# A change to a kernel

A Trainium2 kernel in raw Bass for eight cores. Each change is traced through the code before it is run; then its result is given, and at the end why.

## The inputs

From the reference program:

~~~python
kernel_name = 'mk_cond_seq_d1_seqx_r2_1c7d14'
~~~

The reference program's inputs, by name, type and shape, before any split over the cores:

~~~text
x: float32 [4, 1024, 512]
cond_1024: float32 [4, 512]
L0_cond_Wm: float32 [512, 3072]
L0_cond_bm: float32 [3072]
L0_cond_Lam_re: float32 [128]
L0_cond_Lam_im: float32 [128]
L0_cond_B_re: float32 [128, 512]
L0_cond_B_im: float32 [128, 512]
L0_cond_C_re: float32 [512, 128]
L0_cond_C_im: float32 [512, 128]
L0_cond_D_diag: float32 [512]
L0_cond_log_step: float32 [128]
L0_cond_Wc: float32 [512, 1024]
L0_cond_bc: float32 [1024]
L0_cond_W1: float32 [512, 2048]
L0_cond_b1: float32 [2048]
L0_cond_W2: float32 [2048, 512]
L0_cond_b2: float32 [512]
~~~

## The kernel

This version passes the check below. Parts that the changes do not touch are left out, as marked.

~~~python
from contextlib import ExitStack
import numpy as np
import concourse.bass as bass
from concourse import mybir
F32 = mybir.dt.float32
F32R = mybir.dt.float32r
I32 = mybir.dt.int32
ALU = mybir.AluOpType
ACT = mybir.ActivationFunctionType
P = 128
BATCH, LEN, D = 4, 1024, 512
CORES = 8
PER_SEQ = CORES // BATCH
TOK = LEN // PER_SEQ
TILES = TOK // P
HALVES = 2
HTOK = TOK // HALVES
HTILES = TILES // HALVES
STATES = 128
KD = D // P
HID = 4 * D
# ... lines 22 to 28 stand in the diff
EPS = 1e-5
A1, S1, GA, F1, A2, S2, SF, GF = range(8)
SOURCE = {A1: 1, S1: 0, GA: 2, F1: 4, A2: 6, S2: 7, SF: 3, GF: 5}
FF_MODS = (F1, A2, S2, SF)
LN_MODS = (A1, S1)
ON_TENSOR = (*LN_MODS, GA, *FF_MODS)
MODS = 8
STRIP = 32
SM_BIAS = 0
SM_B1 = SM_BIAS + MODS * KD
SM_D = SM_B1 + FT
SM_RE, SM_IM, SM_STEP, SM_SECOND = (SM_D + KD + i for i in range(4))
SM_UNIT = SM_SECOND + 1
SM_CONST = SM_UNIT + P
FINE = 16
COARSE = HTOK // FINE
# ... lines 45 to 51 left out
    parts = []
    for b in bits:
        m, e = np.frexp(value)
        part = float(np.ldexp(np.round(np.ldexp(m, b)), int(e) - b))
# ... lines 56 to 66 left out
SMALLS = SM_CONST + len(CONSTS)
def build(nc, x_in, prefix_in, cond_in, cond_row_in, small_in, mod_in, rows_in, b_in, c_in, w1_in, w2_in, out):
    with ExitStack() as ctx:
        def sb(name, shape, dt=F32, stack=ctx):
            return stack.enter_context(nc.sbuf_tensor(name, shape, dt))
        def sem(name):
            return ctx.enter_context(nc.semaphore(name))
        def overlaid(*tensors):
            with ExitStack() as stack:
                return [sb(*t, stack=stack) for t in tensors]
        w1_raw, w1_lo, w1_hi = [], [], []
# ... lines 78 to 90 left out
        mod_w, = overlaid(("mod_w", [P, MODS, KD * D]))
# ... lines 92 to 95 left out
        b_raw = sb("b_raw", [P, KD, 2, STATES])
        c_nat, = overlaid(("c_nat", [P, KD, 2, STATES]))
        u2 = sb("u2", [P, KD, HTOK])
        c_gated = sb("c_gated", [P, 2, D])
# ... lines 100 to 108 stand in the diff
        diag = sb("diag", [P, KD, P])
        row_b2 = sb("row_b2", [P, D])
        ff_row = sb("ff_row", [P, D])
        cond_row = sb("cond_row", [P, D])
        small = sb("small", [P, SMALLS])
        cond = sb("cond", [P, KD, STRIP])
        ff_rows = sb("ff_rows", [P, D])
        ones = sb("ones", [P, P])
        mcol = sb("mcol", [P, MODS * KD])
        par = sb("par", [P, MODS * KD])
        dcol = sb("dcol", [P, 2 * KD])
        stats = sb("stats", [P, 3 * TILES, 6])
        moments = sb("moments", [P, 3 * TILES, 2])
        rstd = sb("rstd", [P, 3 * TILES])
# ... lines 123 to 129 stand in the diff
        act_scratch = sb("act_scratch", [P, 1])
        bank = [ctx.enter_context(nc.psum_tensor(f"bank{m}", [P, TOK], F32)) for m in range(8)]
        small_loaded, cond_loaded, cond_row_loaded, b2_loaded = (
            sem(n) for n in ("small_loaded", "cond_loaded", "cond_row_loaded", "b2_loaded"))
# ... lines 134 to 145 stand in the diff
        y_stored = [sem(f"y_stored{n}") for n in range(len(PIECES))]
# ... lines 147 to 160 stand in the diff
        a1_ready, s1_ready, skip_ready, ff_par_ready = (
            sem(n) for n in ("a1_ready", "s1_ready", "skip_ready", "ff_par_ready"))
        c_scaled, c_turned, c_ready, v_ready = (sem(n) for n in ("c_scaled", "c_turned", "c_ready", "v_ready"))
        b_done, rotated_in = sem("b_done"), sem("rotated_in")
        pre_b_done, prefix_summed = sem("pre_b_done"), sem("prefix_summed")
        scanned, states_ready, minus_im_ready = sem("scanned"), sem("states_ready"), sem("minus_im_ready")
        c_done = sem("c_done")
        y_normed, y_turned, u2_copied, u2_hi_done, u2_lo_done = (
            sem(n) for n in ("y_normed", "y_turned", "u2_copied", "u2_hi_done", "u2_lo_done"))
        w1_hi_done, w1_split, w2_hi_done, w2_split = (
            sem(n) for n in ("w1_hi_done", "w1_split", "w2_hi_done", "w2_split"))
        hid_done, gelu_done, h_hi_done, h_lo_done, h_used = (
            sem(n) for n in ("hid_done", "gelu_done", "h_hi_done", "h_lo_done", "h_used"))
        ff_col_ready, ff_diag_ready, ff_row_done, ff_row_ready = (
            sem(n) for n in ("ff_col_ready", "ff_diag_ready", "ff_row_done", "ff_row_ready"))
        y_biased, acc_done, gated = sem("y_biased"), sem("acc_done"), sem("gated")
        def tile(i):
            return slice(i * P, (i + 1) * P)
        def half(h):
            return slice(h * HTOK, (h + 1) * HTOK)
        def param(c, k):
            return par[:, c * KD + k:c * KD + k + 1]
        def params(c):
            return par[:, c * KD:(c + 1) * KD]
        def mods(c):
            return mcol[:, c * KD:(c + 1) * KD]
        def const(i):
            return small[:, SM_CONST + i:SM_CONST + i + 1]
        def c(i):
            return col[:, i:i + 1]
        def coarse(i):
            return grid[:, i, 0:COARSE].unsqueeze(2).to_broadcast([P, COARSE, FINE])
        def fine(i):
            return grid[:, i, COARSE:RAMP].unsqueeze(1).to_broadcast([P, COARSE, FINE])
        def as_grid(o):
# ... lines 196 to 210 stand in the diff
            return bank[TILES + i]
        Y_BANK = (6, 2)
        def y_turn(i, k):
            at = (k % 2) * HTOK + (i % HTILES) * P
            return bank[Y_BANK[i // HTILES] + k // 2][:, at:at + P]
        def y_turned_chunk(h, k):
            return bank[Y_BANK[h] + k // 2][:, (k % 2) * HTOK:(k % 2 + 1) * HTOK]
        ACT_CHUNKS, DVE_CHUNKS = range(KD // 2), range(KD // 2, KD)
        def tokens(step):
            first, end, _ = SCHEDULE[step]
            return slice(first * P, end * P)
        def hidden(step):
            return bank[step % LAG][:, tokens(step)]
# ... lines 224 to 231 stand in the diff
        block = ctx.enter_context(nc.Block())
        @block.sync
        def _(sp):
            def load_mod(c):
                sp.dma_start(mod_w[:, c], mod_in[c]).then_inc(mod_loaded[c], 16)
            def load_w1(g):
                sp.dma_start(w1_raw[g][:], w1_in[g]).then_inc(w1_loaded[g], 16)
            def load_w2(g):
                part = slice(g * GROUP, (g + 1) * GROUP)
                sp.dma_start(w2_raw[:, part], w2_in[:, part]).then_inc(w2_loaded[g], 16)
            sp.dma_start(small[:], small_in).then_inc(small_loaded, 16)
            for i in range(TILES):
# ... lines 244 to 261 stand in the diff
            load_w2(2)
            sp.dma_start(cond_row[:], cond_row_in).then_inc(cond_row_loaded, 16)
            sp.wait_ge(b_done, 2 * HALVES)
            sp.dma_start(b_raw[:].rearrange("p k c s -> p (k c s)"), mod_in[GF, :, 0:2 * D]).then_inc(ff_gate_loaded[0], 16)
# ... lines 266 to 281 left out
        def _(pool):
            steps = [0]
            def side(ins):
                steps[0] += 1
                ins.then_inc(pool_step, 1)
            def then(ins):
                side(ins)
                pool.wait_ge(pool_step, steps[0])
            def ts(o, a, s1, s2=None, op0=ALU.mult, op1=ALU.add):
                then(nc.gpsimd.tensor_scalar(o, a, s1, s2, op0, ALU.bypass if s2 is None else op1))
            def tt(o, a, b, op):
                then(nc.gpsimd.tensor_tensor(o, a, b, op))
            def mul(o, a, b):
                return nc.gpsimd.tensor_tensor(o, a, b, ALU.mult)
            def add(o, a, b):
                return nc.gpsimd.tensor_tensor(o, a, b, ALU.add)
# ... lines 298 to 304 stand in the diff
            then(nc.gpsimd.tensor_copy(n, grid_i[:]))
            pool.wait_ge(small_loaded, 16)
            pool.wait_ge(dt_ready, 1)
            angle, turn = c(4), float(np.float32(1 / (2 * np.pi)))
# ... lines 309 to 318 left out
            ts(turns, n, c(5))
            ts(whole, whole, ROUND, None, ALU.subtract)
# ... lines 321 to 332 stand in the diff
            for f in range(W1_BEFORE_INPUT, GROUP):
                split_w1(f)
# ... lines 335 to 349 left out
        def _(pe):
            def product(dst, w_hi, w_lo, v_hi, v_lo, first, last):
                nc.tensor.matmul(dst, w_hi, v_hi, start=first, stop=False)
                nc.tensor.matmul(dst, w_hi, v_lo, start=False, stop=False)
                return nc.tensor.matmul(dst, w_lo, v_hi, start=False, stop=last)
            unit = small[:, SM_UNIT:SM_UNIT + P]
            def turn(dst, src, i, done):
                for k in range(KD):
                    last = nc.tensor.transpose(dst(k)[:, tile(i)], src[:, i, tile(k)], unit)
                last.then_inc(done, 1)
            def pre_b_product(c):
                for k in range(KD):
                    pe.wait_ge(pre_u_ready, k + 1)
# ... lines 363 to 388 stand in the diff
                last.then_inc(done, 1)
            def ff_modulations():
                for c in FF_MODS:
                    pe.wait_ge(mod_loaded[c], 16)
                for k in range(KD):
                    for j, c in enumerate(FF_MODS):
                        strip = slice(j * STRIP, (j + 1) * STRIP)
# ... lines 396 to 403 left out
            def wide_row(dst, done):
                for k in range(KD):
                    last = nc.tensor.matmul(dst[:, tile(k)], ones[:], diag[:, k], start=True, stop=True)
# ... lines 407 to 437 stand in the diff
                pe.wait_ge(c_scaled, k + 1)
# ... lines 439 to 445 stand in the diff
                if i == C_BANK - TILES:
                    pe.wait_ge(c_ready, 2)
# ... lines 448 to 462 left out
            def turn_y(i):
# ... lines 464 to 466 left out
                last.then_inc(y_turned, 1)
            for i in range(HTILES):
# ... lines 469 to 479 stand in the diff
                g, part = f // GROUP, tile(f % GROUP)
                if step >= LAG:
# ... lines 482 to 492 stand in the diff
                slot = step % LAG
                pe.wait_ge(h_lo_done, step + 1)
# ... lines 495 to 506 left out
                    last.then_inc(h_used, 1)
            for step in range(STEPS):
                w1_product(step)
                if step >= LAG:
                    w2_product(step - LAG)
                if step == C_SECOND_AT:
                    for i in range(HTILES, TILES):
                        skip_product(i)
                    for i in range(HTILES, TILES):
# ... lines 516 to 523 stand in the diff
                    pe.wait_ge(ones_set, 1)
                    pe.wait_ge(ff_diag_ready, 1)
# ... lines 526 to 529 left out
        def _(act):
            steps = [0]
            def then(ins):
                steps[0] += 1
                ins.then_inc(act_step, 1)
                act.wait_ge(act_step, steps[0])
            def copy(o, a):
                return nc.scalar.activation(o, a, ACT.Copy)
            def scaled(o, a, s):
                return nc.scalar.activation(o, a, ACT.Copy, scale=s)
            def affine(o, a, s, b):
                return nc.scalar.activation(o, a, ACT.Identity, scale=s, bias=b)
# ... lines 542 to 560 left out
            polynomial(c(22), RATE, 6, 0)
            exponential(RADIUS, c(21), c(22), col_i[:, 1:2]).then_inc(radius_ready, 1)
# ... lines 563 to 612 stand in the diff
                act.wait_ge(w2_loaded[f // GROUP], 16)
                copy(w2_hi[:, f], w2_raw[:, f]).then_inc(w2_hi_done, 1)
            def ff_input(h):
                act.wait_ge(ff_par_ready, 1)
# ... lines 617 to 627 stand in the diff
                split_w1(f)
            for f in range(W2_AHEAD):
                split_w2(f)
            ff_input(0)
            for step in range(STEPS):
                act.wait_ge(hid_done, step + 1)
                f = SCHEDULE[step][2]
                nc.scalar.activation(hidden(step), hidden(step), ACT.Gelu_apprx_tanh,
                                     bias=small[:, SM_B1 + f:SM_B1 + f + 1]).then_inc(gelu_done, 1)
# ... lines 637 to 655 left out
        def _(dve):
            steps = [0]
            def side(ins):
                steps[0] += 1
                ins.then_inc(dve_step, 1)
            def settle():
                dve.wait_ge(dve_step, steps[0])
            def then(ins):
                side(ins)
                settle()
            def tt(o, a, b, op):
                return nc.vector.tensor_tensor(o, a, b, op)
            def add(o, a, b):
                return tt(o, a, b, ALU.add)
            def sub(o, a, b):
                return tt(o, a, b, ALU.subtract)
            def mul(o, a, b):
                return tt(o, a, b, ALU.mult)
            def stt(o, a, s, b, op0, op1, **k):
                return nc.vector.scalar_tensor_tensor(o, a, s, b, op0, op1, **k)
            def ts(o, a, s1, s2, op0, op1):
                return nc.vector.tensor_scalar(o, a, s1, s2, op0, op1)
            def low(o, whole, hi):
                return sub(o, whole, hi.bitcast(F32))
# ... lines 680 to 706 left out
            def normalize(o, a, i, n):
                return ts(o[:, i], a[:, i], moments[:, n, 0:1], rstd[:, n:n + 1], ALU.subtract, ALU.mult)
            def ff_gate(k):
                dve.wait_ge(ff_gate_loaded[k // 2], 16)
                last = stt(ff_gate_w[k], ff_gate_w[k], 1.0, cond_row[:], ALU.mult, ALU.mult,
                           accum_out=mcol[:, GF * KD + k:GF * KD + k + 1])
# ... lines 713 to 715 left out
                    side(last)
            def bias(c):
# ... lines 718 to 724 stand in the diff
            then(ts(STEP, log_step, -87.0, 88.0, ALU.max, ALU.min))
            then(ts(k, STEP, float(np.float32(1 / np.log(2.0))), ROUND, ALU.mult, ALU.add))
# ... lines 727 to 751 left out
            pre = slice(TILES, 2 * TILES)
# ... lines 753 to 758 stand in the diff
            side(ts(cs, square, TWICE_COS_TERMS[-1], None, ALU.mult, ALU.bypass))
            side(ts(sn, square, SIN_TERMS[-1], None, ALU.mult, ALU.bypass))
            for n, cos_term in enumerate(TWICE_COS_TERMS[-2:0:-1]):
                dve.wait_ge(dve_step, steps[0] - 1)
                side(stt(cs, cs, cos_term, square, ALU.add, ALU.mult))
# ... lines 764 to 800 stand in the diff
            settle()
            rsqrt(own)
# ... lines 803 to 831 stand in the diff
            side(stt(pre_c[:, far], pre_c[:, near], SPAN_C, pre_c[:, far], ALU.mult, ALU.subtract))
            dve.wait_ge(dve_step, steps[0] - 1)
            stt(pre_s[:, far], pre_s[:, near], SPAN_C, pre_s[:, far], ALU.mult, ALU.add).then_inc(prefix_table_ready, 1)
            dve.wait_ge(prefix_table_ready, 1)
            settle()
            def st(i):
                return state[:, i:i + 1]
            for part in range(2):
                dve.wait_ge(pre_b_done, part + 1)
                for j, table in enumerate((pre_c, pre_s)):
# ... lines 842 to 874 stand in the diff
                    last = nc.vector.tensor_tensor_scan(scan, RADIUS.to_broadcast([P, HTOK]), scan, st(8 + 2 * h + j),
# ... lines 876 to 886 left out
            def real_states(h):
# ... lines 888 to 890 left out
                add(z[:, 2, part], z[:, 2, part], part_c[:]).then_inc(states_ready, 1)
            def minus_im_states(h):
                part = half(h)
# ... lines 894 to 900 stand in the diff
            minus_im_states(0)
# ... lines 902 to 913 left out
            def second_normalize(h):
                for i in range(h * HTILES, (h + 1) * HTILES):
                    normalize(x, y, i, 2 * TILES + i).then_inc(y_normed, 1)
            def ff_input(h):
# ... lines 918 to 932 stand in the diff
            second_moments(0)
# ... lines 934 to 963 left out
            for step in range(STEPS):
                dve.wait_ge(h_hi_done, step + 1)
                low(h_part(h_lo, step), hidden(step), h_part(h_hi, step)).then_inc(h_lo_done, 1)
# ... lines 967 to 978 stand in the diff
                if step == NORM_SECOND_AT + HTILES:
# ... lines 980 to 1027 left out
    small = [cols(bias_all[SOURCE[c]]) for c in range(MODS)]
# ... lines 1029 to 1031 left out
        b, part = divmod(core, PER_SEQ)
# ... lines 1033 to 1050 left out
~~~

## The check

Each version is built for the chip and then run in the instruction-level simulator with its race detector on. The run must end, and the outputs must be finite and agree with the reference within bounds. A version can fail by a data race, a semaphore race, a deadlock, NaN or inf, wrong values, a read of memory that it has not written, or a refusal by the build. The simulator fills memory that was never written with NaN and refuses most reads of bytes that still belong to an earlier tile. The race detector takes semaphore waits and drains, with what follows from them, as order. Queue order serves between TensorE's matmuls and transposes, except in the row-tile case below; on another engine it does not order a compute instruction's write after an earlier compute instruction's read, whatever the distance. It also counts as data races, when nothing orders them, two engines on one PSUM bank and 32-partition quadrant, reads included; two matmuls from different row tiles of one tiling mode into one bank and quadrant; and two Pool instructions in which different Q7 cores both read or both write the same 16 partitions, the cores being counted from each operand's start partition. A wait on an engine's compute instruction covers its earlier compute instructions. Most reads of SBUF or PSUM bytes last written under another tensor's name are refused, padding included.

## Change 1, to the kernel above

~~~diff
--- before.py
+++ after.py
@@ -22,7 +22,7 @@
 FT = HID // P
 GROUP = 4
 GROUPS = FT // GROUP
-ALONE = 13
+ALONE = 15
 SCHEDULE = [(0, HTILES if f < ALONE else TILES, f) for f in range(FT)] + [(HTILES, TILES, f) for f in range(ALONE)]
 STEPS = len(SCHEDULE)
 LAG = 2
@@ -100,9 +100,10 @@
         x = sb("x", [P, TILES, D])
         y = sb("y", [P, TILES, D])
         u_hi = sb("u_hi", [P, KD, TOK], F32R)
-        u1, = overlaid(("u1", [P, KD, TOK]))
         u_lo = sb("u_lo", [P, KD, TOK], F32R)
+        u1, = overlaid(("u1", [P, KD, TOK + HALVES]))
         h_hi, h_lo = sb("h_hi", [P, LAG, TOK], F32R), sb("h_lo", [P, LAG, TOK], F32R)
+        sb("u1_end", [P, KD * HALVES])
         out_c, out_s = sb("out_c", [P, HTOK]), sb("out_s", [P, HTOK])
         part_c, part_s = sb("part_c", [P, HTOK]), sb("part_s", [P, HTOK])
         decay = sb("decay", [P, HTOK])
@@ -123,7 +124,7 @@
         shift_ln = sb("shift_ln", [P, 2 * TILES])
         newton = sb("newton", [P, 2, 2 * TILES])
         state = sb("state", [P, 16])
-        col = sb("col", [P, 24])
+        col = sb("col", [P, 36])
         col_i = sb("col_i", [P, 2], I32)
         grid = sb("grid", [P, 6, RAMP])
         grid_i = sb("grid_i", [P, RAMP], I32)
@@ -134,12 +135,15 @@
         prefix_loaded = [sem(f"prefix_loaded{i}") for i in range(TILES)]
         x_loaded = [sem(f"x_loaded{i}") for i in range(TILES)]
         mod_loaded = [sem(f"mod_loaded{c}") for c in range(MODS)]
-        ln_rows_done, ln_rows_copied, ln_cols_turned = (
-            sem(n) for n in ("ln_rows_done", "ln_rows_copied", "ln_cols_turned"))
+        a1_rows_done, a1_rows_copied, a1_cols_turned = (
+            sem(n) for n in ("a1_rows_done", "a1_rows_copied", "a1_cols_turned"))
+        s1_rows_done, s1_rows_copied, s1_cols_turned = (
+            sem(n) for n in ("s1_rows_done", "s1_rows_copied", "s1_cols_turned"))
         gate_rows_done, gate_rows_copied, gate_cols_turned = (
             sem(n) for n in ("gate_rows_done", "gate_rows_copied", "gate_cols_turned"))
         ff_gate_loaded = [sem(f"ff_gate_loaded{n}") for n in range(2)]
         b_loaded, c_loaded = sem("b_loaded"), sem("c_loaded")
+        w1_first_loaded = sem("w1_first_loaded")
         w1_loaded = [sem(f"w1_loaded{g}") for g in range(GROUPS)]
         w2_loaded = [sem(f"w2_loaded{g}") for g in range(GROUPS)]
         y_out = [sem(f"y_out{n}") for n in range(len(PIECES))]
@@ -147,14 +151,17 @@
         pool_step, dve_step, act_step = sem("pool_step"), sem("dve_step"), sem("act_step")
         ones_set = sem("ones_set")
         dt_ready, rate_clipped, radius_ready = (sem(n) for n in ("dt_ready", "rate_clipped", "radius_ready"))
-        turns_ready = sem("turns_ready")
-        prefix_table_ready = sem("prefix_table_ready")
+        turns_ready, series_ready, angle_tables_ready = (
+            sem(n) for n in ("turns_ready", "series_ready", "angle_tables_ready"))
+        near_table_ready, prefix_table_ready, table_sums_ready = (
+            sem(n) for n in ("near_table_ready", "prefix_table_ready", "table_sums_ready"))
         gain_ready, gain_scaled, out_table_ready = (
             sem(n) for n in ("gain_ready", "gain_scaled", "out_table_ready"))
         own_rstd_ready, pre_rstd_ready = sem("own_rstd_ready"), sem("pre_rstd_ready")
         x_normed, x_late_normed, x_turned, u1_ready = (
             sem(n) for n in ("x_normed", "x_late_normed", "x_turned", "u1_ready"))
-        pre_normed, pre_turned, pre_u_ready = sem("pre_normed"), sem("pre_turned"), sem("pre_u_ready")
+        pre_normed, pre_late_normed, pre_turned, pre_u_ready = (
+            sem(n) for n in ("pre_normed", "pre_late_normed", "pre_turned", "pre_u_ready"))
         mod_dve = sem("mod_dve")
         ff_rows_done, ff_rows_copied, ff_cols_turned, cols_biased = (
             sem(n) for n in ("ff_rows_done", "ff_rows_copied", "ff_cols_turned", "cols_biased"))
@@ -196,15 +203,28 @@
             return o.rearrange("p (a b) -> p a b", b=FINE)
         DT, RADIUS, RATE, STEP = c(0), c(1), c(2), c(3)
         GAIN_RE, GAIN_IM, INVERSE = c(17), c(18), c(10)
+        SPAN_C, SPAN_S = c(22), c(23)
+        SUM_C, MINUS_SUM_S, MINUS_SUM_C = c(24), c(25), c(26)
+        NEAR_C, NEAR_S = c(27), c(28)
+        first_sin, first_cos = (grid[:, j, COARSE:COARSE + 1] for j in (1, 2))
+        re, im, log_step = (small[:, i:i + 1] for i in (SM_RE, SM_IM, SM_STEP))
+        second_core = small[:, SM_SECOND:SM_SECOND + 1]
         OWN_B, PRE_B = ((0, 1), (2, 3)), (4, 5)
         C_BANK = 6
-        LN_ROW_BANK, LN_COL_BANK, GATE_ROW_BANK, GATE_COL_BANK = 0, 1, 6, 7
-        X_ON_VECTOR = range(TILES // 2, TILES)
+        A1_BANKS, S1_BANKS, GATE_BANKS = (0, 1), (6, 7), (6, 7)
+        PRE_ON_VECTOR = X_ON_VECTOR = range(TILES // 2, TILES)
         FF_ROW_BANK, FF_COL_BANK = 0, 1
         def x_bank(k):
             return bank[k]
         def own_b(h, part):
             return bank[OWN_B[h][part]][:, 0:HTOK]
+        def shift_b(part):
+            return bank[OWN_B[0][part]][:, HTOK:HTOK + 1]
+        def by_half(a):
+            return a.rearrange("p (h t) -> p h t", h=HALVES)
+        def u1_half(k, h, extra=0):
+            start = h * (HTOK + 1)
+            return u1[:, k, start:start + HTOK + extra]
         def pre_bank(k):
             return bank[KD + k]
         def tile_bank(i):
@@ -224,8 +244,8 @@
         def h_part(h, step):
             return h[:, step % LAG, tokens(step)]
         FF_BANK = 2
-        STATES_SECOND_AT, C_SECOND_AT, NORM_SECOND_AT, TURN_SECOND_AT, INPUT_SECOND_AT = 0, 4, 5, 9, 10
-        FF_MOD_AT, FF_GATE_AT, GATES_AT = 14, 19, 22
+        STATES_SECOND_AT, C_SECOND_AT, NORM_SECOND_AT, TURN_SECOND_AT, INPUT_SECOND_AT = 0, 6, 7, 11, 12
+        FF_MOD_AT, FF_GATE_AT, GATES_AT = 15, 20, 23
         ff_gate_w = [b_raw[:].rearrange("p k c s -> p (k c s)")[:, 0:D], b_raw[:].rearrange("p k c s -> p (k c s)")[:, D:2 * D],
                      c_gated[:, 0], c_gated[:, 1]]
         W1_AHEAD, W2_AHEAD, W1_BEFORE_INPUT = GROUP, 1, 2
@@ -244,18 +264,21 @@
                 sp.dma_start(prefix[:, i], prefix_in[i]).then_inc(prefix_loaded[i], 16)
             sp.dma_start(cond[:], cond_in).then_inc(cond_loaded, 16)
             load_mod(A1)
-            load_mod(S1)
             sp.dma_start(b_raw[:], b_in).then_inc(b_loaded, 16)
             for i in range(TILES):
                 sp.dma_start(x[:, i], x_in[i]).then_inc(x_loaded[i], 16)
+            load_mod(S1)
             load_mod(GA)
             sp.dma_start(c_nat[:], c_in).then_inc(c_loaded, 16)
-            load_w1(0)
-            for c in FF_MODS:
+            for c in FF_MODS[:-1]:
                 load_mod(c)
-            sp.wait_ge(ln_rows_done, 2)
+            sp.dma_start(w1_raw[0][:, :, 0:HTOK], w1_in[0, :, :, 0:HTOK]).then_inc(w1_first_loaded, 16)
+            load_mod(FF_MODS[-1])
+            sp.dma_start(w1_raw[0][:, :, HTOK:TOK], w1_in[0, :, :, HTOK:TOK]).then_inc(w1_loaded[0], 16)
+            sp.wait_ge(a1_rows_done, 1)
             load_w2(0)
             load_w1(1)
+            sp.wait_ge(s1_rows_done, 1)
             load_w2(1)
             load_w1(2)
             sp.wait_ge(gate_rows_done, 1)
@@ -298,7 +321,6 @@
             def sub(o, a, b):
                 return nc.gpsimd.tensor_tensor(o, a, b, ALU.subtract)
             nc.gpsimd.memset(ones[:], 1.0).then_inc(ones_set, 1)
-            im = small[:, SM_IM:SM_IM + 1]
             side(nc.gpsimd.iota(grid_i[:, 0:COARSE], pattern=[[FINE, COARSE]], base=0, channel_multiplier=0))
             then(nc.gpsimd.iota(grid_i[:, COARSE:RAMP], pattern=[[1, FINE]], base=1, channel_multiplier=0))
             n = grid[:, 0]
@@ -321,12 +343,42 @@
             tt(turns, turns, whole, ALU.subtract)
             ts(whole, n, c(6))
             add(turns, turns, whole).then_inc(turns_ready, 1)
+            pool.wait_ge(series_ready, 1)
+            side(mul(as_grid(cos[:]), coarse(2), fine(2)))
+            side(mul(as_grid(part_c[:]), coarse(1), fine(1)))
+            side(mul(as_grid(sin[:]), coarse(1), fine(2)))
+            then(mul(as_grid(part_s[:]), coarse(2), fine(1)))
+            sub(cos[:], cos[:], part_c[:]).then_inc(angle_tables_ready, 1)
+            add(sin[:], sin[:], part_s[:]).then_inc(angle_tables_ready, 1)
+            pool.wait_ge(radius_ready, 1)
+            side(nc.gpsimd.tensor_scalar(c(11), first_cos, RADIUS, 1.0, ALU.mult, ALU.subtract))
+            then(mul(c(12), first_sin, RADIUS))
+            side(mul(c(13), c(11), re))
+            side(mul(c(14), c(12), im))
+            side(mul(c(15), c(12), re))
+            then(mul(c(16), c(11), im))
+            side(add(c(13), c(13), c(14)))
+            then(sub(c(15), c(15), c(16)))
+            side(nc.gpsimd.tensor_scalar(GAIN_RE, c(13), INVERSE, 2.0, ALU.mult, ALU.mult))
+            nc.gpsimd.tensor_scalar(GAIN_IM, c(15), INVERSE, 2.0, ALU.mult, ALU.mult).then_inc(gain_ready, 1)
+            pool.wait_ge(near_table_ready, 2)
+            side(nc.gpsimd.tensor_scalar(c(29), SPAN_C, 1.0, None, ALU.add, ALU.bypass))
+            side(mul(c(30), SPAN_S, NEAR_S))
+            then(add(NEAR_C, NEAR_C, second_core))
+            side(mul(c(31), SPAN_S, NEAR_C))
+            side(mul(c(32), c(29), NEAR_C))
+            then(mul(c(33), c(29), NEAR_S))
+            side(sub(SUM_C, c(32), c(30)))
+            then(add(c(34), c(33), c(31)))
+            side(nc.gpsimd.tensor_scalar(MINUS_SUM_C, SUM_C, -1.0, None, ALU.mult, ALU.bypass))
+            then(nc.gpsimd.tensor_scalar(MINUS_SUM_S, c(34), -1.0, None, ALU.mult, ALU.bypass))
+            nc.gpsimd.memset(c(35), 0.0).then_inc(table_sums_ready, 1)
             def split_w1(f, count=1):
                 g, part = f // GROUP, slice(f % GROUP * P, (f % GROUP + count) * P)
                 pool.wait_ge(w1_hi_done, f + count)
                 sub(w1_lo[g][:, :, part], w1_raw[g][:, :, part], w1_hi[g][:, :, part].bitcast(F32))\
                     .then_inc(w1_split, count)
-            pool.wait_ge(prefix_table_ready, 1)
+            pool.wait_ge(minus_im_ready, 1)
             for f in range(W1_BEFORE_INPUT):
                 split_w1(f)
             pool.wait_ge(u2_lo_done, KD)
@@ -363,26 +415,21 @@
                     last = nc.tensor.matmul(bank[PRE_B[c]][:], b_raw[:, k, c], pre_u[:, k],
                                             start=(k == 0), stop=(k == KD - 1))
                 last.then_inc(pre_b_done, 1)
-            def own_b_product(h, c):
-                for k in range(KD):
+            def own_b_product(h, c, ks=range(KD)):
+                extra = 1 if h == 0 else 0
+                for k in ks:
                     pe.wait_ge(u1_ready, k + 1)
-                    last = nc.tensor.matmul(own_b(h, c), b_raw[:, k, c], u1[:, k, half(h)],
+                    last = nc.tensor.matmul(bank[OWN_B[h][c]][:, 0:HTOK + extra], b_raw[:, k, c], u1_half(k, h, extra),
                                             start=(k == 0), stop=(k == KD - 1))
-                last.then_inc(b_done, 1)
-            def ln_rows(c):
+                    if k == KD - 1:
+                        last.then_inc(b_done, 1)
+            def mod_rows(c, to, done):
                 pe.wait_ge(mod_loaded[c], 16)
-                for k in (0, 2, 1, 3):
-                    at = (LN_MODS.index(c) * 2 + k // 2) * STRIP
-                    last = nc.tensor.matmul(bank[LN_ROW_BANK][at:at + STRIP, :], cond[:, k], mod_w[:, c, k * D:(k + 1) * D],
-                                            start=(k % 2 == 0), stop=(k % 2 == 1))
-                last.then_inc(ln_rows_done, 1)
-            def gate_rows():
-                pe.wait_ge(mod_loaded[GA], 16)
                 for k in range(KD):
                     strip = slice(k * STRIP, (k + 1) * STRIP)
-                    last = nc.tensor.matmul(bank[GATE_ROW_BANK][strip, :], cond[:, k], mod_w[:, GA, k * D:(k + 1) * D],
+                    last = nc.tensor.matmul(bank[to][strip, :], cond[:, k], mod_w[:, c, k * D:(k + 1) * D],
                                             start=True, stop=True)
-                last.then_inc(gate_rows_done, 1)
+                last.then_inc(done, 1)
             def turn_rows(to, done):
                 for k in range(KD):
                     last = nc.tensor.transpose(bank[to][:, tile(k)], ff_rows[:, tile(k)], unit)
@@ -407,31 +454,37 @@
                 last.then_inc(done, 1)
             pe.wait_ge(small_loaded, 16)
             pe.wait_ge(cond_loaded, 16)
-            ln_rows(A1)
-            for i in range(TILES):
-                if i == 2:
-                    ln_rows(S1)
+            pe.wait_ge(pre_late_normed, 1)
+            turn(pre_bank, prefix, PRE_ON_VECTOR[0], pre_turned)
+            mod_rows(A1, A1_BANKS[0], a1_rows_done)
+            pe.wait_ge(pre_late_normed, len(PRE_ON_VECTOR))
+            for i in PRE_ON_VECTOR[1:]:
+                turn(pre_bank, prefix, i, pre_turned)
+            for i in range(PRE_ON_VECTOR.start):
                 pe.wait_ge(pre_normed, i + 1)
                 turn(pre_bank, prefix, i, pre_turned)
-            pe.wait_ge(ln_rows_copied, 1)
-            turn_rows(LN_COL_BANK, ln_cols_turned)
+            pe.wait_ge(a1_rows_copied, 1)
+            turn_rows(A1_BANKS[1], a1_cols_turned)
             pe.wait_ge(b_loaded, 16)
-            pre_b_product(0)
+            for c in range(2):
+                pre_b_product(c)
             pe.wait_ge(pre_u_ready, KD)
-            gate_rows()
+            mod_rows(S1, S1_BANKS[0], s1_rows_done)
             pe.wait_ge(a1_ready, 1)
-            pe.wait_ge(s1_ready, 1)
-            for i in range(TILES):
-                if i in X_ON_VECTOR:
-                    pe.wait_ge(x_late_normed, X_ON_VECTOR.index(i) + 1)
-                else:
-                    pe.wait_ge(x_normed, i + 1)
+            for i in X_ON_VECTOR:
+                pe.wait_ge(x_late_normed, X_ON_VECTOR.index(i) + 1)
                 turn(x_bank, y, i, x_turned)
+            pe.wait_ge(s1_rows_copied, 1)
+            turn_rows(S1_BANKS[1], s1_cols_turned)
+            for i in range(X_ON_VECTOR.start):
+                pe.wait_ge(x_normed, i + 1)
+                turn(x_bank, y, i, x_turned)
+            mod_rows(GA, GATE_BANKS[0], gate_rows_done)
+            own_b_product(0, 0)
             pe.wait_ge(gate_rows_copied, 1)
-            turn_rows(GATE_COL_BANK, gate_cols_turned)
-            pre_b_product(1)
-            for c in range(2):
-                own_b_product(0, c)
+            pe.wait_ge(s1_ready, 2)
+            turn_rows(GATE_BANKS[1], gate_cols_turned)
+            own_b_product(0, 1)
             own_b_product(1, 0)
             pe.wait_ge(skip_ready, 1)
             for k in range(KD):
@@ -439,7 +492,6 @@
                 for part in range(2):
                     last = nc.tensor.transpose(bank[C_BANK + part][:, tile(k)], c_nat[:, k, part], unit)
             last.then_inc(c_turned, 1)
-            own_b_product(1, 1)
             def skip_product(i):
                 pe.wait_ge(v_ready, i // HTILES + 1)
                 pe.wait_ge(prefix_summed, 1)
@@ -469,11 +521,13 @@
                 skip_product(i)
             for i in range(HTILES):
                 c_product(i)
+            own_b_product(1, 1, range(0, KD // 2))
             pe.wait_ge(rotated_in, 1)
             ff_modulations()
             ff_turn()
             for i in range(HTILES):
                 turn_y(i)
+            own_b_product(1, 1, range(KD // 2, KD))
             pe.wait_ge(cols_biased, 1)
             def w1_product(step):
                 first, end, f = SCHEDULE[step]
@@ -482,11 +536,18 @@
                     pe.wait_ge(h_lo_done, step - LAG + 1)
                 if step < FT:
                     pe.wait_ge(w1_split, f + 1)
-                for j, k in enumerate((*DVE_CHUNKS, *ACT_CHUNKS)):
+                chunks = (*DVE_CHUNKS, *ACT_CHUNKS)
+                done = (end // HTILES - 1) * KD
+                for j, k in enumerate(chunks):
                     if step in (0, ALONE):
-                        pe.wait_ge(u2_lo_done, (end // HTILES - 1) * KD + j + 1)
-                    last = product(hidden(step), w1_hi[g][:, k, part], w1_lo[g][:, k, part],
-                                   u_hi[:, k, tokens(step)], u_lo[:, k, tokens(step)], j == 0, j == KD - 1)
+                        pe.wait_ge(u2_hi_done, done + j + 1)
+                    nc.tensor.matmul(hidden(step), w1_hi[g][:, k, part], u_hi[:, k, tokens(step)], start=(j == 0), stop=False)
+                    nc.tensor.matmul(hidden(step), w1_lo[g][:, k, part], u_hi[:, k, tokens(step)], start=False, stop=False)
+                for j, k in enumerate(chunks):
+                    if step in (0, ALONE):
+                        pe.wait_ge(u2_lo_done, done + j + 1)
+                    last = nc.tensor.matmul(hidden(step), w1_hi[g][:, k, part], u_lo[:, k, tokens(step)], start=False,
+                                            stop=(j == KD - 1))
                 last.then_inc(hid_done, 1)
             def w2_product(step):
                 first, end, f = SCHEDULE[step]
@@ -516,8 +577,7 @@
                         c_product(i)
                 if step == TURN_SECOND_AT:
                     pe.wait_ge(rotated_in, HALVES)
-                    pe.wait_ge(u2_copied, len(ACT_CHUNKS))
-                    pe.wait_ge(u2_lo_done, len(DVE_CHUNKS))
+                    pe.wait_ge(u2_lo_done, KD)
                     for i in range(HTILES, TILES):
                         turn_y(i)
                 if step == FF_GATE_AT:
@@ -563,50 +623,53 @@
             def normalize(o, a, i, n):
                 return affine(o[:, i], a[:, i], rstd[:, n:n + 1], shift_ln[:, n:n + 1])
             act.wait_ge(pre_rstd_ready, 1)
-            for i in range(TILES):
+            for i in range(PRE_ON_VECTOR.start):
                 normalize(prefix, prefix, i, TILES + i).then_inc(pre_normed, 1)
-            def modulated(u, src, k, done):
-                affine(u[:, k], src(k)[:], param(A1, k), param(S1, k)).then_inc(done, 1)
-            act.wait_ge(ln_rows_done, 2)
-            copy(ff_rows[:], bank[LN_ROW_BANK][:]).then_inc(ln_rows_copied, 1)
+            act.wait_ge(a1_rows_done, 1)
+            copy(ff_rows[:], bank[A1_BANKS[0]][:]).then_inc(a1_rows_copied, 1)
             act.wait_ge(pre_turned, TILES)
             act.wait_ge(a1_ready, 1)
-            act.wait_ge(s1_ready, 1)
             for k in range(KD):
-                modulated(pre_u, pre_bank, k, pre_u_ready)
+                scaled(pre_u[:, k], pre_bank(k)[:], param(A1, k)).then_inc(pre_u_ready, 1)
             act.wait_ge(own_rstd_ready, 1)
             for i in range(X_ON_VECTOR.start):
                 normalize(y, x, i, i).then_inc(x_normed, 1)
-            act.wait_ge(ln_cols_turned, 1)
-            act.wait_ge(gate_rows_done, 1)
-            copy(ff_rows[:], bank[GATE_ROW_BANK][:]).then_inc(gate_rows_copied, 1)
             act.wait_ge(gain_ready, 1)
+            act.wait_ge(angle_tables_ready, 2)
             scaled(part_c[:], sin[:], GAIN_IM).then_inc(gain_scaled, 1)
             scaled(part_s[:], cos[:], GAIN_IM).then_inc(gain_scaled, 1)
+            act.wait_ge(a1_cols_turned, 1)
+            act.wait_ge(s1_rows_done, 1)
+            copy(ff_rows[:], bank[S1_BANKS[0]][:]).then_inc(s1_rows_copied, 1)
             act.wait_ge(x_turned, TILES)
+            act.wait_ge(s1_ready, 2)
             for k in range(KD):
-                modulated(u1, x_bank, k, u1_ready)
+                affine(by_half(u1[:, k])[:, :, 0:HTOK], by_half(x_bank(k)[:]), param(A1, k), param(S1, k))\
+                    .then_inc(u1_ready, 1)
+            act.wait_ge(s1_cols_turned, 1)
+            act.wait_ge(gate_rows_done, 1)
+            copy(ff_rows[:], bank[GATE_BANKS[0]][:]).then_inc(gate_rows_copied, 1)
             act.wait_ge(skip_ready, 1)
             act.wait_ge(c_loaded, 16)
             for k in range(KD):
                 scaled(c_nat[:, k], c_nat[:, k], dcol[:, k:k + 1]).then_inc(c_scaled, 1)
             def split_w1(f, count=1):
                 g, part = f // GROUP, slice(f % GROUP * P, (f % GROUP + count) * P)
-                act.wait_ge(w1_loaded[g], 16)
+                act.wait_ge(w1_first_loaded if f < HTOK // P else w1_loaded[g], 16)
                 copy(w1_hi[g][:, :, part], w1_raw[g][:, :, part]).then_inc(w1_hi_done, count)
-            for f in range(W1_BEFORE_INPUT):
-                split_w1(f)
             def skip_input(h):
                 act.wait_ge(pre_b_done, 2)
                 act.wait_ge(u1_ready, KD)
                 for k in range(KD):
-                    last = scaled(v[:, k, half(h)], u1[:, k, half(h)], dcol[:, KD + k:KD + k + 1])
+                    last = scaled(v[:, k, half(h)], u1_half(k, h), dcol[:, KD + k:KD + k + 1])
                 last.then_inc(v_ready, 1)
             skip_input(0)
             act.wait_ge(c_turned, 1)
             for part in range(2):
                 copy(c_gated[:, part], bank[C_BANK + part][:]).then_inc(c_ready, 1)
             skip_input(1)
+            for f in range(W1_BEFORE_INPUT):
+                split_w1(f)
             def split_w2(f):
                 if f % GROUP == 0 and f // GROUP < GROUPS - 1:
                     act.wait_ge(ff_rows_done, 1)
@@ -617,11 +680,10 @@
                 act.wait_ge(y_turned, (h + 1) * HTILES)
                 if h:
                     act.wait_ge(u2_lo_done, KD)
-                for k in ACT_CHUNKS:
-                    affine(u2[:, k], y_turned_chunk(h, k), param(A2, k), param(S2, k)).then_inc(u2_copied, 1)
-                for j, k in enumerate(ACT_CHUNKS):
-                    act.wait_ge(u2_copied, h * len(ACT_CHUNKS) + j + 1)
-                    copy(u_hi[:, k, half(h)], u2[:, k]).then_inc(u2_hi_done, 1)
+                for k in (*DVE_CHUNKS, *ACT_CHUNKS):
+                    affine(u_hi[:, k, half(h)], y_turned_chunk(h, k), param(A2, k), param(S2, k)).then_inc(u2_hi_done, 1)
+                    if k in ACT_CHUNKS:
+                        affine(u2[:, k], y_turned_chunk(h, k), param(A2, k), param(S2, k)).then_inc(u2_copied, 1)
             act.wait_ge(ff_rows_done, 1)
             copy(ff_rows[:], bank[FF_ROW_BANK][:]).then_inc(ff_rows_copied, 1)
             for f in range(W1_BEFORE_INPUT, GROUP):
@@ -718,7 +780,6 @@
                 return small[:, SM_BIAS + c * KD:SM_BIAS + (c + 1) * KD]
             def mod(c, k):
                 return mcol[:, c * KD + k:c * KD + k + 1]
-            re, im, log_step = (small[:, i:i + 1] for i in (SM_RE, SM_IM, SM_STEP))
             d_col = small[:, SM_D:SM_D + KD]
             dve.wait_ge(small_loaded, 16)
             k, f = c(19), c(20)
@@ -753,6 +814,11 @@
             first_stats(range(TILES, 2 * TILES), prefix_loaded, prefix)
             rsqrt(pre)
             shifts(pre).then_inc(pre_rstd_ready, 1)
+            for i in PRE_ON_VECTOR:
+                normalize(prefix, prefix, i, TILES + i).then_inc(pre_late_normed, 1)
+            def strip_sums(c, from_bank):
+                parts = bank[from_bank][:].rearrange("p (k j r) -> p k j r", k=KD, r=STRIP)[:, :, :, 0]
+                then(nc.vector.tensor_reduce(mods(c), parts, mybir.AxisListType.X, ALU.add))
             dve.wait_ge(turns_ready, 1)
             turns, square, sn, cs = grid[:, 1], grid[:, 2], grid[:, 3], grid[:, 4]
             then(mul(square, turns, turns))
@@ -764,37 +830,18 @@
                 if n < len(SIN_TERMS) - 2:
                     dve.wait_ge(dve_step, steps[0] - 1)
                     side(stt(sn, sn, SIN_TERMS[-2 - n], square, ALU.add, ALU.mult))
-            settle()
+            dve.wait_ge(a1_cols_turned, 1)
+            strip_sums(A1, A1_BANKS[1])
+            stt(params(A1), mods(A1), 1.0, bias(A1), ALU.add, ALU.add).then_inc(a1_ready, 1)
             side(ts(cs, cs, TWICE_COS_TERMS[0], None, ALU.add, ALU.bypass))
             then(stt(sn, sn, SIN_TERMS[0], turns, ALU.add, ALU.mult))
             side(mul(turns, cs, sn))
             then(mul(sn, sn, sn))
-            then(ts(grid[:, 2], sn, -2.0, 1.0, ALU.mult, ALU.add))
-            dve.wait_ge(radius_ready, 1)
-            dve.wait_ge(ones_set, 1)
-            side(nc.vector.tensor_tensor_scan(decay[:], RADIUS.to_broadcast([P, HTOK]),
-                                              ones[:, 0:1].to_broadcast([P, HTOK]),
-                                              small[:, SM_SECOND:SM_SECOND + 1], ALU.mult, ALU.mult))
-            side(mul(as_grid(cos[:]), coarse(2), fine(2)))
-            then(mul(as_grid(part_c[:]), coarse(1), fine(1)))
-            side(sub(cos[:], cos[:], part_c[:]))
-            side(mul(as_grid(sin[:]), coarse(1), fine(2)))
-            then(mul(as_grid(part_s[:]), coarse(2), fine(1)))
-            side(add(sin[:], sin[:], part_s[:]))
+            ts(grid[:, 2], sn, -2.0, 1.0, ALU.mult, ALU.add).then_inc(series_ready, 1)
             own = slice(0, TILES)
-            def own_stats(i):
+            for i in range(TILES):
                 dve.wait_ge(x_loaded[i], 16)
                 side(nc.vector.bn_stats(stats[:, i], x[:, i]))
-            for i in range(TILES // 2):
-                own_stats(i)
-            dve.wait_ge(ln_cols_turned, 1)
-            parts = bank[LN_COL_BANK][:].rearrange("p (k c j r) -> p k c j r", k=KD, c=2, r=STRIP)[:, :, :, :, 0]
-            then(nc.vector.tensor_reduce(mcol[:, A1 * KD:(S1 + 1) * KD].rearrange("p (c k) -> p k c", k=KD), parts,
-                                         mybir.AxisListType.X, ALU.add))
-            stt(params(A1), mods(A1), 1.0, bias(A1), ALU.add, ALU.add).then_inc(a1_ready, 1)
-            add(params(S1), mods(S1), bias(S1)).then_inc(s1_ready, 1)
-            for i in range(TILES // 2, TILES):
-                own_stats(i)
             settle()
             for i in range(TILES):
                 side(nc.vector.bn_aggr(moments[:, i], stats[:, i]))
@@ -803,29 +850,26 @@
             shifts(own).then_inc(own_rstd_ready, 1)
             for i in X_ON_VECTOR:
                 normalize(y, x, i, i).then_inc(x_late_normed, 1)
-            first_sin, first_cos = (grid[:, j, COARSE:COARSE + 1] for j in (1, 2))
-            SPAN_C, SPAN_S = c(22), c(23)
             last_of, near, far = slice(HTOK - 1, HTOK), slice(0, HTOK), slice(HTOK, TOK)
-            side(ts(c(11), first_cos, RADIUS, 1.0, ALU.mult, ALU.subtract))
-            side(mul(c(12), first_sin, RADIUS))
+            dve.wait_ge(radius_ready, 1)
+            dve.wait_ge(ones_set, 1)
+            then(nc.vector.tensor_tensor_scan(decay[:], RADIUS.to_broadcast([P, HTOK]),
+                                              ones[:, 0:1].to_broadcast([P, HTOK]), second_core, ALU.mult, ALU.mult))
+            dve.wait_ge(angle_tables_ready, 2)
             side(mul(SPAN_C, decay[:, last_of], cos[:, last_of]))
             side(mul(SPAN_S, decay[:, last_of], sin[:, last_of]))
-            side(nc.vector.tensor_copy(pre_c[:, 0:1], small[:, SM_SECOND:SM_SECOND + 1]))
+            side(nc.vector.tensor_copy(pre_c[:, 0:1], second_core))
             side(nc.vector.memset(pre_s[:, 0:1], 0.0))
-            dve.wait_ge(dve_step, steps[0] - 4)
-            side(mul(c(13), c(11), re))
-            side(mul(c(14), c(12), im))
-            side(mul(c(15), c(12), re))
-            side(mul(c(16), c(11), im))
-            side(mul(pre_c[:, 1:HTOK], decay[:, 0:HTOK - 1], cos[:, 0:HTOK - 1]))
-            dve.wait_ge(dve_step, steps[0] - 1)
-            side(add(c(13), c(13), c(14)))
-            side(sub(c(15), c(15), c(16)))
-            side(mul(pre_s[:, 1:HTOK], decay[:, 0:HTOK - 1], sin[:, 0:HTOK - 1]))
-            dve.wait_ge(dve_step, steps[0] - 1)
-            side(ts(GAIN_RE, c(13), INVERSE, 2.0, ALU.mult, ALU.mult))
-            ts(GAIN_IM, c(15), INVERSE, 2.0, ALU.mult, ALU.mult).then_inc(gain_ready, 1)
+            stt(pre_c[:, 1:HTOK], decay[:, 0:HTOK - 1], 1.0, cos[:, 0:HTOK - 1], ALU.mult, ALU.mult, accum_out=NEAR_C)\
+                .then_inc(near_table_ready, 1)
             settle()
+            stt(pre_s[:, 1:HTOK], decay[:, 0:HTOK - 1], 1.0, sin[:, 0:HTOK - 1], ALU.mult, ALU.mult, accum_out=NEAR_S)\
+                .then_inc(near_table_ready, 1)
+            dve.wait_ge(s1_cols_turned, 1)
+            strip_sums(S1, S1_BANKS[1])
+            add(params(S1), mods(S1), bias(S1)).then_inc(s1_ready, 1)
+            add(u1[:, :, HTOK], mods(S1), bias(S1)).then_inc(s1_ready, 1)
+            dve.wait_ge(near_table_ready, 2)
             side(ts(pre_c[:, far], pre_s[:, near], SPAN_S, None, ALU.mult, ALU.bypass))
             side(ts(pre_s[:, far], pre_c[:, near], SPAN_S, None, ALU.mult, ALU.bypass))
             dve.wait_ge(dve_step, steps[0] - 1)
@@ -842,33 +886,44 @@
                     side(stt(z[:, 2 * part + j], bank[PRE_B[part]][:], 1.0, table[:],
                              ALU.mult, ALU.mult, accum_out=st(2 * part + j)))
                 if part == 0:
-                    dve.wait_ge(gate_cols_turned, 1)
-                    parts = bank[GATE_COL_BANK][:].rearrange("p (k j r) -> p k j r", k=KD, r=STRIP)[:, :, :, 0]
-                    then(nc.vector.tensor_reduce(mods(GA), parts, mybir.AxisListType.X, ALU.add))
-                    then(add(dcol[:, 0:KD], mods(GA), bias(GA)))
-                    mul(dcol[:, KD:2 * KD], dcol[:, 0:KD], d_col).then_inc(skip_ready, 1)
                     dve.wait_ge(gain_scaled, 1)
                     side(stt(out_c[:], cos[:], GAIN_RE, part_c[:], ALU.mult, ALU.subtract))
                     dve.wait_ge(gain_scaled, 2)
                     stt(out_s[:], sin[:], GAIN_RE, part_s[:], ALU.mult, ALU.add).then_inc(out_table_ready, 1)
-            settle()
+            dve.wait_ge(gate_cols_turned, 1)
+            strip_sums(GA, GATE_BANKS[1])
+            then(add(dcol[:, 0:KD], mods(GA), bias(GA)))
+            mul(dcol[:, KD:2 * KD], dcol[:, 0:KD], d_col).then_inc(skip_ready, 1)
             side(sub(st(8), st(0), st(3)))
             stt(st(9), st(2), -1.0, st(1), ALU.mult, ALU.subtract).then_inc(prefix_summed, 1)
-            def rotate_in(h):
+            dve.wait_ge(prefix_summed, 1)
+            settle()
+            def rotate_real(h):
                 part = half(h)
                 dve.wait_ge(b_done, 2 * h + 1)
                 side(mul(z[:, 0, part], own_b(h, 0), cos[:]))
                 side(mul(z[:, 1, part], own_b(h, 0), sin[:]))
+                if h == 0:
+                    dve.wait_ge(table_sums_ready, 1)
+                    side(stt(st(8), shift_b(0), SUM_C, st(8), ALU.mult, ALU.add))
+                    side(stt(st(9), shift_b(0), MINUS_SUM_S, st(9), ALU.mult, ALU.add))
+            def rotate_imag(h):
+                part = half(h)
                 dve.wait_ge(b_done, 2 * h + 2)
                 side(mul(z[:, 2, part], own_b(h, 1), sin[:]))
-                then(mul(z[:, 3, part], own_b(h, 1), cos[:]))
+                side(mul(z[:, 3, part], own_b(h, 1), cos[:]))
+                if h == 0:
+                    dve.wait_ge(dve_step, steps[0] - 2)
+                    side(stt(st(8), shift_b(1), MINUS_SUM_S, st(8), ALU.mult, ALU.add))
+                    side(stt(st(9), shift_b(1), MINUS_SUM_C, st(9), ALU.mult, ALU.add))
+            def rotate_sum(h):
+                part = half(h)
+                settle()
                 side(add(z[:, 0, part], z[:, 0, part], z[:, 2, part]))
                 sub(z[:, 1, part], z[:, 1, part], z[:, 3, part]).then_inc(rotated_in, 1)
             def recur(h):
                 part = half(h)
                 dve.wait_ge(rotated_in, h + 1)
-                if h == 0:
-                    dve.wait_ge(prefix_summed, 1)
                 settle()
                 for j in range(2):
                     scan = z[:, j, part]
@@ -894,7 +949,9 @@
                 side(mul(z[:, 3, part], out_c[:], z[:, 1, part]))
                 then(mul(part_s[:], out_s[:], z[:, 0, part]))
                 sub(z[:, 3, part], z[:, 3, part], part_s[:]).then_inc(minus_im_ready, 1)
-            rotate_in(0)
+            rotate_real(0)
+            rotate_imag(0)
+            rotate_sum(0)
             recur(0)
             dve.wait_ge(out_table_ready, 1)
             real_states(0)
@@ -918,15 +975,12 @@
                 dve.wait_ge(y_turned, (h + 1) * HTILES)
                 for k in DVE_CHUNKS:
                     side(ts(u2[:, k], y_turned_chunk(h, k), param(A2, k), param(S2, k), ALU.mult, ALU.add))
-                for k in DVE_CHUNKS:
-                    dve.wait_ge(dve_step, steps[0] - 1)
-                    side(nc.vector.tensor_copy(u_hi[:, k, half(h)], u2[:, k]))
                 settle()
             def ff_input_lo(h):
-                for k in DVE_CHUNKS:
-                    low(u_lo[:, k, half(h)], u2[:, k], u_hi[:, k, half(h)]).then_inc(u2_lo_done, 1)
-                for j, k in enumerate(ACT_CHUNKS):
-                    dve.wait_ge(u2_hi_done, h * len(ACT_CHUNKS) + j + 1)
+                for j, k in enumerate((*DVE_CHUNKS, *ACT_CHUNKS)):
+                    dve.wait_ge(u2_hi_done, h * KD + j + 1)
+                    if k in ACT_CHUNKS:
+                        dve.wait_ge(u2_copied, h * len(ACT_CHUNKS) + ACT_CHUNKS.index(k) + 1)
                     low(u_lo[:, k, half(h)], u2[:, k], u_hi[:, k, half(h)]).then_inc(u2_lo_done, 1)
             for i in range(HTILES):
                 residual(i)
@@ -967,12 +1021,16 @@
                 if step + W2_AHEAD < FT:
                     split_w2(step + W2_AHEAD)
                 if step == STATES_SECOND_AT:
-                    rotate_in(1)
+                    rotate_real(1)
                 if step == STATES_SECOND_AT + 1:
+                    rotate_imag(1)
+                if step == STATES_SECOND_AT + 2:
+                    rotate_sum(1)
+                if step == STATES_SECOND_AT + 3:
                     recur(1)
-                if step == STATES_SECOND_AT + 2:
+                if step == STATES_SECOND_AT + 4:
                     real_states(1)
-                if step == STATES_SECOND_AT + 3:
+                if step == STATES_SECOND_AT + 5:
                     minus_im_states(1)
                 if NORM_SECOND_AT <= step < NORM_SECOND_AT + HTILES:
                     residual(HTILES + step - NORM_SECOND_AT)
~~~

### Trace

1. Hunks in order.
- ALONE 13→15; the second half starts at step 15.
- u_lo keeps its own space; u1 becomes [P, 4, 514], overlaid on h_hi, h_lo and u1_end.
- col grows from 24 to 36 columns.
- New semaphores: a1_*, s1_*, w1_first_loaded, series_ready, angle_tables_ready, near_table_ready, table_sums_ready, pre_late_normed.
- Names for columns 22 to 28, bank pairs (0,1), (6,7), (6,7), shift_b and u1_half.
- Stage steps are renumbered; the sync loads are reordered and w1 group 0 is split.
- Pool takes over the angle tables, gain and table sums, and waits on minus_im_ready.
- PE: modulation rows per modulation, own_b_product with an extra column and a split K range, w1_product in two passes.
- ACT: pre_u without shift, by_half u1, a new ff_input.
- DVE: prefix tiles 2 and 3, strip_sums, near sums, rotate_real/imag/sum, a reduced ff_input, a changed ff_input_lo.

2. Does u1 fit its overlay? u1 takes 4*514*4 = 8224 bytes; h_hi and h_lo take 4096 each and u1_end takes 32, so 8224. Half 0 is columns 0..255, the shift column is 256, half 1 is 257..512. `by_half(u1[:, k])[:, :, 0:HTOK]` writes exactly the two halves, and `add(u1[:, :, HTOK], ...)` writes column 256. ACT waits `s1_ready, 2` before u1_ready, so PE's 257-column read finds every column written.

3. Can h_hi be written before u1 is read for the last time? ACT's skip_input(1) reads u1, and the first h_hi write follows hid_done 1. `split_w1(f)` for f = 0, 1 now comes after skip_input(1); Pool waits on w1_hi_done, PE on w1_split, ACT on hid_done. PE's last u1 read, `own_b_product(1, 1, range(KD // 2, KD))`, precedes step 0. The chain closes this.

4. Sync loads. Columns 0..255 of w1 group 0 hold f = 0, 1, which is what `f < HTOK // P` selects (256//128 = 2). The DMAs after a1_rows_done and s1_rows_done may land on mod_w slots; the layout is in lines 78 to 95, left out, so nothing is concluded there.

5. Early PSUM use. mod_rows(A1) writes the four quadrants of bank 0; ACT copies it after a1_rows_done; bank 1 takes the transpose; DVE sums it before a1_ready, and PE writes x_bank 0..3 only after a1_ready. For S1, banks 6 and 7 are pre_bank(2) and (3), released by `pe.wait_ge(pre_u_ready, KD)`. GA rows rewrite bank 6 after s1_rows_copied; the GA transpose rewrites bank 7 after `s1_ready, 2`, which follows DVE's sum. ff_rows is overwritten by ACT after a1_cols_turned and s1_cols_turned. All ordered.

6. Cycle? PE's u1_ready needs ACT, which needs s1_ready from DVE, which needs angle_tables_ready from Pool, which needs series_ready from DVE. That last needs a1_cols_turned, which PE gives early. gate_rows_copied needs gate_rows_done, issued before own_b_product(0, 0). No loop closes.

7. Pool tables. `then` after the four products drains pool_step, so the sub and add read finished data; ACT rewrites part_c only after `angle_tables_ready, 2`. The gain operands re, im and RADIUS are behind small_loaded and radius_ready. The writer of INVERSE is not printed. SUM_C = (1+SPAN_C)*NEAR_C − SPAN_S*NEAR_S, with NEAR_C including second_core, matches the doubled table; c(34) matches the sine sum. The final memset follows drained sums.

8. DVE signs. st(8) gains b0*SUM_C − b1*SUM_S and st(9) gains −b0*SUM_S − b1*SUM_C, consistent with st(0)−st(3) and −st(2)−st(1). The second pair waits `steps[0] - 2`, which covers the first pair. The removed settle is replaced by `then` inside strip_sums.

9. own_b_product(1, 1) is split around ff_modulations and turn_y. Bank 3 is untouched between: the modulations use the FF banks 0 and 1, turn_y for the first half uses 6 and 7. `rotated_in` 1 covers DVE's reads of banks 0 and 1, shift_b included.

10. ff_input, bank by bank. `y_turned_chunk(h, k)` is `bank[Y_BANK[h] + k // 2]`. Before, ACT read k = 0, 1 (bank 6, or 2 for h = 1) and DVE read k = 2, 3 (bank 7, or 3). Now ACT runs `for k in (*DVE_CHUNKS, *ACT_CHUNKS)` with `affine(u_hi[:, k, half(h)], y_turned_chunk(h, k), ...)`, so its first two reads are k = 2, 3 in bank 7. DVE still runs `side(ts(u2[:, k], y_turned_chunk(h, k), ...))` for k = 2, 3, also in bank 7, on all partitions.

11. Does anything order those reads at h = 0? ACT waits ff_par_ready and y_turned 2; DVE waits y_turned 2. DVE's next contact is `dve.wait_ge(u2_hi_done, h * KD + j + 1)` in ff_input_lo, after its ts. Neither function signals the other before reading. Only a late ff_par_ready, in left-out lines, could separate them.

12. At h = 1 the bank is 3. ACT adds `u2_lo_done, KD`, met from the first half; DVE waits y_turned 4. Suppose both call it at INPUT_SECOND_AT = 12: ACT gets there after its own step, DVE after h_hi_done 13. ACT's hid_done 15 rests on h_lo_done 13, which is DVE's low at step 12; that low appears to precede DVE's stage blocks, so it would not cover ff_input(1). The ACT call site is left out; an ACT call before step 12's h_hi would order this half, yet would not help h = 0.

13. The Trainium skill's PSUM page says ScalarE and VectorE reading the same bank and quadrant together raise a collision, read against read included, and that guarding must be by bank and quadrant. Distinct destinations u_hi and u2 do not help.

14. The rest. w1_product waits u2_hi_done, then u2_lo_done, in matching chunk order; u2_lo for ACT chunks waits u2_copied. PE's second turn waits u2_lo_done KD. Nothing fails here.

15. Weighing: the overlay, semaphores, sums and bank reuse close. The unordered ACT and DVE reads of bank 7, and likely bank 3, do not close on any printed line. The forecast is a data race through a PSUM bank conflict; the only doubt is the unseen placement of ff_par_ready and of the second-half calls.

Verdict before the run: it fails with a data race (chance of passing: 12 in 100).

### Result

The version failed with a data race.

~~~text
PsumBankConflict: PSUM bank conflict (core 0): DVE READ(bank7) and the earlier Activation READ(bank7) both use PSUM bank 7, partitions 0-31, and nothing orders them: the earlier instruction is Activation instruction #52 and engine DVE is only synchronized with Activation instructions through #48.
Prior Instruction I-1233 : ACT Activation wait:S[y_turned]>=2 out=[dt.float32r@u_hi_set+1024:[[2048, 128], [1, 256]]] in=[dt.float32@bank7_set:[[512, 128], [1, 256]], dt.float32@par_set+22:[[32, 128], [1, 1]], dt.float32@par_set+18:[[32, 128], [1, 1]], 0] func=ActivationFunctionType.Identity  update:S[u2_hi_done]++1
Current Instruction I-1734 : DVE TensorScalarPtr wait:S[y_turned]>=2 out=[dt.float32@u2_set+512:[[1024, 128], [1, 256]]] in=[dt.float32@bank7_set:[[512, 128], [1, 256]], dt.float32@par_set+18:[[32, 128], [1, 1]], dt.float32@par_set+22:[[32, 128], [1, 1]]] op0=AluOpType.mult reverse0=False op1=AluOpType.add reverse1=False apply_transpose=False is_tensor_scalar_addr=False is_scalar_tensor_tensor=False is_tensor_tensor_scan=False negate_second_output=False  update:S[dve_step]++1
~~~

## Trying a fix

Steps 10 and 11 found this: Activation I-1233 reads bank7 into u_hi, DVE I-1734 reads it into u2, both behind only y_turned>=2. DVE must wait for ACT's two DVE_CHUNKS reads, counted by u2_hi_done; in ff_input(h) that also covers bank 3, step 12.

~~~diff
--- before.py
+++ after.py
@@ -974,4 +974,5 @@
             def ff_input(h):
                 dve.wait_ge(y_turned, (h + 1) * HTILES)
+                dve.wait_ge(u2_hi_done, h * KD + len(DVE_CHUNKS))
                 for k in DVE_CHUNKS:
                     side(ts(u2[:, k], y_turned_chunk(h, k), param(A2, k), param(S2, k), ALU.mult, ALU.add))
~~~

ACT reads chunks 2 and 3 first, so counts 2 and 6 of u2_hi_done release bank 7 and bank 3; its remaining reads use banks 6 and 2. ACT needs nothing from DVE's same ff_input, and ff_input_lo already waits on this semaphore, so a deadlock is unlikely. The remaining risk is an unseen call site that places DVE's second wait too early, or a later fault that the race hid. Chance of passing: 84 in 100.

The patched version failed with a data race.

~~~text
RaceCondition: Single-core race (core 0)
WRITE(w1_hi2) without proper synchronization with prior op READ(pre_u) which is PE instruction #243, but this WRITE is only synchronized with PE instructions through #242.
Prior Instruction I-573 :  PE Matmult wait:S[c_ready]>=2 out=[dt.float32@bank6_set:[[512, 128], [1, 128]]] in=[dt.float32@small_set+56:[[194, 128], [1, 128]], dt.float32@pre_u_set+256:[[2048, 128], [1, 128]]] start_tensor_calc=True stop_tensor_calc=False is_transpose=True tile_size=(128, 128) tile_position=(0, 0) 
Current Instruction I-1300 : ACT Activation wait:S[w1_loaded2]>=16 out=[dt.float32r@w1_hi2_set+256:[[2048, 128], [512, 4], [1, 128]]] in=[dt.float32@w1_raw2_set+256:[[2048, 128], [512, 4], [1, 128]], 0, 1, 0] func=ActivationFunctionType.Copy  update:S[w1_hi_done]++1
~~~

### A second try, on top of the first

The bank 7 report is gone; a race it hid now shows. PE #243 (I-573) transposes columns 256 to 383 of pre_u into bank6 behind c_ready: likely skip_product(2), with v lying on pre_u. ACT I-1300 writes w1_hi2 from column 256, so f = 10, likely split at step 6. PE issues w1_product(6) and w2_product(4) before the C_SECOND_AT block, so ACT's count, likely h_used, ends at #242. Moving C_SECOND_AT from 4 to 6 set this off: at 4 the block preceded hid_done 7. ACT must wait past the block before it splits f = 10. Count 8 of hid_done comes from w1_product(7), which PE runs after the whole block. This keeps the new schedule and also covers c_product's reads.

~~~diff
--- before.py
+++ after.py
@@ -656,4 +656,6 @@
             def split_w1(f, count=1):
                 g, part = f // GROUP, slice(f % GROUP * P, (f % GROUP + count) * P)
+                if f == 2 * GROUP + HTILES:
+                    act.wait_ge(hid_done, C_SECOND_AT + 2)
                 act.wait_ge(w1_first_loaded if f < HTOK // P else w1_loaded[g], 16)
                 copy(w1_hi[g][:, :, part], w1_raw[g][:, :, part]).then_inc(w1_hi_done, count)
~~~

The wait puts f = 10, and f = 11 after it, behind the second half's skip and C products. w1_product(7) needs w1_split 8 and h_lo_done 6, both from earlier ACT work, and the block needs DVE's step 5, so no loop is expected. If the left-out loop splits f = 10 before an earlier hidden copy, it would deadlock. Another shared slot, read later under the renumbered steps, may still race. Chance of passing: 69 in 100.

The patched version passed the check.

The runs confirm that both reported races are gone; the patched version was not run on a chip. It cures both faults, giving up the overlap of ACT's and DVE's bank 7 reads. Waiting for `w1_product(7)` orders more than needed; a count after `skip_product` would be narrower. The second try guessed at left-out lines: `v` on `pre_u`, the `h_used` wait and ACT's split step. The first's "behind only y_turned>=2" is false: ACT also has `act.wait_ge(ff_par_ready, 1)`.

## Why change 1 failed

The deciding rule for the first fault is per bank and quadrant, reads included; it comes from the Trainium skill's PSUM page and the check. In the passing kernel the banks kept the engines apart: ACT read chunks 0 and 1, DVE chunks 2 and 3. The skill reports that overlapping ScalarE and VectorE reads there raise an error and mostly return wrong data, so on a chip the results could be wrong when they overlap (not run).

The second fault is a write after a read across engines, on bytes that two names share. PE's order protects ACT's write only if ACT waits, directly or through another engine, for a count that PE gives after its last read. With the C block at step 4, any wait on `hid_done` 7 covered it, since `w1_product(6)` comes later in PE's order. With the block at step 6, that count comes before it. That ACT had waited for no PE count later than #242 when it wrote is what the message reports; that `h_used` 5, from `w2_product(4)`, was its wait is inferred, as the rest of the loop is left out.

The trace in hindsight. Steps 10 and 11 decided it, with step 13 supplying the rule. Step 1 is wrong that `u_lo` keeps its own space: before the change `u1` was overlaid on `u_lo`, which only now gets space of its own. The result settles step 11's doubt: `ff_par_ready` did not separate the two reads for h = 0. The bank 3 conflict for h = 1 in step 12 stays open in the failing version (not run), because both call sites and ACT's write of `h_hi` are left out. In the patched version count 6 of `u2_hi_done` orders those reads.

The trace missed the second fault. Step 1 lists the renumbered stages, but no step asks which buffers the moved `C_SECOND_AT` block still reads; step 3 makes that test for `u1` alone. Steps 4 and 7 rightly left the mod_w layout and the writer of `INVERSE` to left-out lines.

To carry over. When a change gives one engine another engine's chunks of a PSUM tensor, list the bank each engine reads and look for a wait between them. ScalarE and VectorE reads of one bank and quadrant need order even when their destinations differ. When a stage moves to a later step, check again each write that its old place kept behind its reads.
